# A separate trip length for the tensor engine's chunk loop in the message edge pass

A Trainium2 kernel in raw Bass, reviewed for correctness before it was run.

## The reference

~~~python
import numpy as np
import jax
import jax.numpy as jnp
def _softmax(x, axis=-1):
    return jax.nn.softmax(x, axis=axis)
def _gelu(x):
    return jax.nn.gelu(x, approximate=True)
def _silu(x):
    return jax.nn.silu(x)
def _sigmoid(x):
    return jax.nn.sigmoid(x)
def _layernorm(x, axis=-1, eps=1e-05):
    m = jnp.mean(x, axis=axis, keepdims=True)
    v = jnp.var(x, axis=axis, keepdims=True)
    return (x - m) / jnp.sqrt(v + eps)
def _scatter_add(tgt, idx, src, axis=0):
    return tgt.at[idx].add(src)
def _segment_sum(src, seg, n):
    return jax.ops.segment_sum(src, seg, n)
kernel_name = 'mk_gnn_preln_d4_gnn_r8_5c631a'
def setup_inputs(seed: int=0):
    np.random.seed(seed)
    _w = jnp.asarray
    def _rec_inputs():
        import jax
        import jax.numpy as jnp
        _gk = jax.random.key(seed)
        x = -0.000202 + 1 * jax.random.normal(jax.random.fold_in(_gk, 1), (12500, 64), jnp.float32)
        src = jax.random.randint(jax.random.fold_in(_gk, 2), (200000,), 0, 12500, jnp.int32)
        dst = jax.random.randint(jax.random.fold_in(_gk, 3), (200000,), 0, 12500, jnp.int32)
        _o = jnp.argsort(dst, stable=True)
        src = src[_o]
        dst = dst[_o]
        edge_attr_64 = -8.16379e-05 + 0.999858 * jax.random.normal(jax.random.fold_in(_gk, 12), (200000, 64), jnp.float32)
        edge_weight = jax.random.uniform(jax.random.fold_in(_gk, 14), (200000,), jnp.float32, 0.0, 0.999999)
        edge_weight_n2 = jax.random.uniform(jax.random.fold_in(_gk, 15), (200000,), jnp.float32, 0.0, 0.999999)
        return (x, src, dst, edge_attr_64, edge_weight, edge_weight_n2)
    x, src, dst, edge_attr_64, edge_weight, edge_weight_n2 = _rec_inputs()
    def _L0_gnn_setup():
        import jax, jax.numpy as jnp
        import numpy as np
        N_NODES = 12500
        N_EDGES = 200000
        D = 64
        def _mlp(x, W1, b1, W2, b2):
            return jnp.dot(jax.nn.relu(jnp.dot(x, W1) + b1), W2) + b2
        key = jax.random.key(seed)
        ks = jax.random.split(key, 12)
        s = lambda fan_in: 1.0 / np.sqrt(fan_in)
        return {'node_x': jax.random.normal(ks[0], (N_NODES, D), jnp.float32), 'edge_x': jax.random.normal(ks[1], (N_EDGES, D), jnp.float32), 'sources': jax.random.randint(ks[2], (N_EDGES,), 0, N_NODES), 'targets': jax.random.randint(ks[3], (N_EDGES,), 0, N_NODES), 'msg_W1': jax.random.normal(ks[4], (3 * D, D), jnp.float32) * s(3 * D), 'msg_b1': jnp.zeros((D,), jnp.float32), 'msg_W2': jax.random.normal(ks[5], (D, D), jnp.float32) * s(D), 'msg_b2': jnp.zeros((D,), jnp.float32), 'upd_W1': jax.random.normal(ks[6], (2 * D, D), jnp.float32) * s(2 * D), 'upd_b1': jnp.zeros((D,), jnp.float32), 'upd_W2': jax.random.normal(ks[7], (D, D), jnp.float32) * s(D), 'upd_b2': jnp.zeros((D,), jnp.float32)}
    _L0_gnn_all = _L0_gnn_setup()
    _L0_gnn_in = {k: v for k, v in _L0_gnn_all.items() if k in ('msg_W1', 'msg_b1', 'msg_W2', 'msg_b2', 'upd_W1', 'upd_b1', 'upd_W2', 'upd_b2')}
    del _L0_gnn_all
    def _L1_gnn_setup():
        import jax, jax.numpy as jnp
        import numpy as np
        N, E, D_IN, D_OUT = (8192, 131072, 64, 64)
        EPS = 1e-08
        key = jax.random.key(seed)
        ks = jax.random.split(key, 8)
        h = jax.random.normal(ks[0], (N, D_IN), dtype=jnp.float32)
        edge_index = jax.random.randint(ks[1], (2, E), 0, N, dtype=jnp.int64 if jax.config.jax_enable_x64 else jnp.int32)
        adj_v = jax.random.uniform(ks[2], (E,), dtype=jnp.float32)
        deg_v = jax.random.uniform(ks[3], (E,), dtype=jnp.float32)
        W = jax.random.normal(ks[4], (D_IN, D_OUT), dtype=jnp.float32) / np.sqrt(D_IN)
        b = jax.random.normal(ks[5], (D_OUT,), dtype=jnp.float32) * 0.01
        deg_coeff = jnp.array([0.5, 0.0], dtype=jnp.float32)
        coeff_param = jnp.zeros((3,), dtype=jnp.float32)
        scale_param = 2.0 * jnp.ones((1,), dtype=jnp.float32)
        return {'h': h, 'edge_index': edge_index, 'adj_v': adj_v, 'deg_v': deg_v, 'W': W, 'b': b, 'deg_coeff': deg_coeff, 'coeff_param': coeff_param, 'scale_param': scale_param}
    _L1_gnn_all = _L1_gnn_setup()
    _L1_gnn_in = {k: v for k, v in _L1_gnn_all.items() if k in ('W', 'b', 'deg_coeff', 'coeff_param', 'scale_param')}
    del _L1_gnn_all
    def _L2_gnn_setup():
        import jax, jax.numpy as jnp
        import numpy as np
        N_NODES = 12500
        N_EDGES = 200000
        IN_DIM = 64
        HID_DIM = 64
        def _sage_conv(h, src, dst, W_l, b_l, W_r, num_nodes):
            msgs = h[src]
            agg = jax.ops.segment_sum(msgs, dst, num_segments=num_nodes)
            deg = jax.ops.segment_sum(jnp.ones((src.shape[0],), h.dtype), dst, num_segments=num_nodes)
            mean = agg / jnp.maximum(deg, 1.0)[:, None]
            return mean @ W_l + b_l + h @ W_r
        key = jax.random.key(seed)
        ks = jax.random.split(key, 8)
        s = 1.0 / np.sqrt(IN_DIM)
        return {'x': jax.random.normal(ks[0], (N_NODES, IN_DIM), dtype=jnp.float32), 'edge_index': jax.random.randint(ks[1], (2, N_EDGES), 0, N_NODES, dtype=jnp.int64), 'W1_l': jax.random.normal(ks[2], (IN_DIM, HID_DIM), dtype=jnp.float32) * s, 'b1_l': jnp.zeros((HID_DIM,), dtype=jnp.float32), 'W1_r': jax.random.normal(ks[3], (IN_DIM, HID_DIM), dtype=jnp.float32) * s, 'W2_l': jax.random.normal(ks[4], (HID_DIM, HID_DIM), dtype=jnp.float32) * s, 'b2_l': jnp.zeros((HID_DIM,), dtype=jnp.float32), 'W2_r': jax.random.normal(ks[5], (HID_DIM, HID_DIM), dtype=jnp.float32) * s}
    _L2_gnn_all = _L2_gnn_setup()
    _L2_gnn_in = {k: v for k, v in _L2_gnn_all.items() if k in ('W1_l', 'b1_l', 'W1_r', 'W2_l', 'b2_l', 'W2_r')}
    del _L2_gnn_all
    def _L3_gnn_setup():
        import jax, jax.numpy as jnp
        import numpy as np
        N_NODES = 6250
        N_EDGES = 150000
        IN_FEATS = 64
        OUT_FEATS = 64
        NEG_SLOPE = 0.01
        key = jax.random.key(seed)
        k1, k2, k3, k4, k5, k6 = jax.random.split(key, 6)
        feature = jax.random.normal(k1, (N_NODES, IN_FEATS), dtype=jnp.float32)
        attn_w = jax.random.normal(k2, (2 * IN_FEATS, 1), dtype=jnp.float32) * 0.1
        lin_w = jax.random.normal(k3, (OUT_FEATS, 2 * IN_FEATS), dtype=jnp.float32) * 0.1
        lin_b = jax.random.normal(k4, (OUT_FEATS,), dtype=jnp.float32) * 0.1
        src = jax.random.randint(k5, (N_EDGES,), 0, N_NODES, dtype=jnp.int32)
        dst = jax.random.randint(k6, (N_EDGES,), 0, N_NODES, dtype=jnp.int32)
        return {'feature': feature, 'attn_w': attn_w, 'lin_w': lin_w, 'lin_b': lin_b, 'src': src, 'dst': dst}
    _L3_gnn_all = _L3_gnn_setup()
    _L3_gnn_in = {k: v for k, v in _L3_gnn_all.items() if k in ('attn_w', 'lin_w', 'lin_b')}
    del _L3_gnn_all
    return {'x': x, 'src': src, 'dst': dst, 'edge_attr_64': edge_attr_64, 'edge_weight': edge_weight, 'edge_weight_n2': edge_weight_n2, 'L0_gnn_msg_W1': _L0_gnn_in['msg_W1'], 'L0_gnn_msg_b1': _L0_gnn_in['msg_b1'], 'L0_gnn_msg_W2': _L0_gnn_in['msg_W2'], 'L0_gnn_msg_b2': _L0_gnn_in['msg_b2'], 'L0_gnn_upd_W1': _L0_gnn_in['upd_W1'], 'L0_gnn_upd_b1': _L0_gnn_in['upd_b1'], 'L0_gnn_upd_W2': _L0_gnn_in['upd_W2'], 'L0_gnn_upd_b2': _L0_gnn_in['upd_b2'], 'L1_gnn_W': _L1_gnn_in['W'], 'L1_gnn_b': _L1_gnn_in['b'], 'L1_gnn_deg_coeff': _L1_gnn_in['deg_coeff'], 'L1_gnn_coeff_param': _L1_gnn_in['coeff_param'], 'L1_gnn_scale_param': _L1_gnn_in['scale_param'], 'L2_gnn_W1_l': _L2_gnn_in['W1_l'], 'L2_gnn_b1_l': _L2_gnn_in['b1_l'], 'L2_gnn_W1_r': _L2_gnn_in['W1_r'], 'L2_gnn_W2_l': _L2_gnn_in['W2_l'], 'L2_gnn_b2_l': _L2_gnn_in['b2_l'], 'L2_gnn_W2_r': _L2_gnn_in['W2_r'], 'L3_gnn_attn_w': _L3_gnn_in['attn_w'], 'L3_gnn_lin_w': _L3_gnn_in['lin_w'], 'L3_gnn_lin_b': _L3_gnn_in['lin_b']}
def reference(x, src, dst, edge_attr_64, edge_weight, edge_weight_n2, L0_gnn_msg_W1, L0_gnn_msg_b1, L0_gnn_msg_W2, L0_gnn_msg_b2, L0_gnn_upd_W1, L0_gnn_upd_b1, L0_gnn_upd_W2, L0_gnn_upd_b2, L1_gnn_W, L1_gnn_b, L1_gnn_deg_coeff, L1_gnn_coeff_param, L1_gnn_scale_param, L2_gnn_W1_l, L2_gnn_b1_l, L2_gnn_W1_r, L2_gnn_W2_l, L2_gnn_b2_l, L2_gnn_W2_r, L3_gnn_attn_w, L3_gnn_lin_w, L3_gnn_lin_b):
    import jax
    import jax.numpy as jnp
    def _L0_gnn_ref(node_x, edge_x, sources, targets, msg_W1, msg_b1, msg_W2, msg_b2, upd_W1, upd_b1, upd_W2, upd_b2):
        import jax, jax.numpy as jnp
        import numpy as np
        N_NODES = 12500
        N_EDGES = 200000
        D = 64
        def _mlp(x, W1, b1, W2, b2):
            return jnp.dot(jax.nn.relu(jnp.dot(x, W1) + b1), W2) + b2
        num_nodes = node_x.shape[0]
        source_x = jnp.take(node_x, sources, axis=0)
        target_x = jnp.take(node_x, targets, axis=0)
        message_in = jnp.concatenate((source_x, target_x, edge_x), axis=1)
        message_x = _mlp(message_in, msg_W1, msg_b1, msg_W2, msg_b2)
        agg = jax.ops.segment_sum(message_x, targets, num_segments=num_nodes)
        update_in = jnp.concatenate((agg, node_x), axis=1)
        return _mlp(update_in, upd_W1, upd_b1, upd_W2, upd_b2)
    def _L1_gnn_ref(h, edge_index, adj_v, deg_v, W, b, deg_coeff, coeff_param, scale_param):
        import jax, jax.numpy as jnp
        import numpy as np
        N, E, D_IN, D_OUT = (8192, 131072, 64, 64)
        EPS = 1e-08
        n_nodes = h.shape[0]
        Wh = h @ W + b
        row, col = (edge_index[0], edge_index[1])
        sc = jax.nn.softplus(deg_coeff[0] * deg_v + deg_coeff[1])
        Wr = Wh[row]
        Wc = Wh[col]
        dot = jnp.sum(Wr * Wc, axis=-1)
        nr = jnp.sqrt(jnp.sum(Wr * Wr, axis=-1))
        nc = jnp.sqrt(jnp.sum(Wc * Wc, axis=-1))
        sim = dot / jnp.maximum(nr * nc, EPS)
        sim_pos = jax.nn.relu(sim)
        sim_neg = -jax.nn.relu(-sim)
        no_diag = (row != col).astype(Wh.dtype)
        base = adj_v * sc * no_diag
        prop_pos = jax.ops.segment_sum((base * sim_pos)[:, None] * Wc, row, num_segments=n_nodes)
        prop_neg = jax.ops.segment_sum((base * sim_neg)[:, None] * Wc, row, num_segments=n_nodes)
        coeff = jax.nn.softmax(coeff_param)
        scale = jax.nn.softplus(scale_param)
        return scale * (coeff[0] * prop_pos + coeff[1] * prop_neg + coeff[2] * Wh)
    def _L2_gnn_ref(x, edge_index, W1_l, b1_l, W1_r, W2_l, b2_l, W2_r):
        import jax, jax.numpy as jnp
        import numpy as np
        N_NODES = 12500
        N_EDGES = 200000
        IN_DIM = 64
        HID_DIM = 64
        def _sage_conv(h, src, dst, W_l, b_l, W_r, num_nodes):
            msgs = h[src]
            agg = jax.ops.segment_sum(msgs, dst, num_segments=num_nodes)
            deg = jax.ops.segment_sum(jnp.ones((src.shape[0],), h.dtype), dst, num_segments=num_nodes)
            mean = agg / jnp.maximum(deg, 1.0)[:, None]
            return mean @ W_l + b_l + h @ W_r
        src, dst = (edge_index[0], edge_index[1])
        n = x.shape[0]
        h = jax.nn.relu(_sage_conv(x, src, dst, W1_l, b1_l, W1_r, n))
        out = jax.nn.relu(_sage_conv(h, src, dst, W2_l, b2_l, W2_r, n))
        return out
    def _L3_gnn_ref(feature, attn_w, lin_w, lin_b, src, dst):
        import jax, jax.numpy as jnp
        import numpy as np
        N_NODES = 6250
        N_EDGES = 150000
        IN_FEATS = 64
        OUT_FEATS = 64
        NEG_SLOPE = 0.01
        N = feature.shape[0]
        a_src, a_dst = (attn_w[:IN_FEATS, 0], attn_w[IN_FEATS:, 0])
        e = jax.nn.leaky_relu(feature[src] @ a_src + feature[dst] @ a_dst, negative_slope=NEG_SLOPE)
        emax = jax.ops.segment_max(e, dst, num_segments=N)
        emax = jnp.where(jnp.isfinite(emax), emax, 0.0)
        ex = jnp.exp(e - emax[dst])
        denom = jax.ops.segment_sum(ex, dst, num_segments=N)
        num = jax.ops.segment_sum(ex[:, None] * feature[src], dst, num_segments=N)
        hm = jnp.where(denom[:, None] > 0, num / denom[:, None], 0.0)
        h = jnp.concatenate([feature, hm], axis=1) @ lin_w.T + lin_b
        return jax.nn.relu(h)
    edge_index = jnp.stack([src, dst])
    h = jnp.maximum(_layernorm(x, axis=-1), 0.0)
    x = x + _L0_gnn_ref(h, edge_attr_64, src, dst, L0_gnn_msg_W1, L0_gnn_msg_b1, L0_gnn_msg_W2, L0_gnn_msg_b2, L0_gnn_upd_W1, L0_gnn_upd_b1, L0_gnn_upd_W2, L0_gnn_upd_b2)
    h = jnp.maximum(_layernorm(x, axis=-1), 0.0)
    x = x + _L1_gnn_ref(h, edge_index, edge_weight, edge_weight_n2, L1_gnn_W, L1_gnn_b, L1_gnn_deg_coeff, L1_gnn_coeff_param, L1_gnn_scale_param)
    h = jnp.maximum(_layernorm(x, axis=-1), 0.0)
    x = x + _L2_gnn_ref(h, edge_index, L2_gnn_W1_l, L2_gnn_b1_l, L2_gnn_W1_r, L2_gnn_W2_l, L2_gnn_b2_l, L2_gnn_W2_r)
    h = jnp.maximum(_layernorm(x, axis=-1), 0.0)
    x = x + _L3_gnn_ref(h, L3_gnn_attn_w, L3_gnn_lin_w, L3_gnn_lin_b, src, dst)
    return x
_drawn_inputs = setup_inputs
def setup_inputs(seed=0):
    import zlib
    import numpy as np
    out = dict(_drawn_inputs(seed))
    spreads = {'L0_gnn_msg_b1': (0.0, 0.1),
     'L0_gnn_msg_b2': (0.0, 0.1),
     'L0_gnn_upd_b1': (0.0, 0.336),
     'L0_gnn_upd_b2': (0.0, 0.326),
     'L1_gnn_coeff_param': (0.0, 0.1),
     'L2_gnn_b1_l': (0.0, 0.753),
     'L2_gnn_b2_l': (0.0, 0.539)}
    factors = {'edge_weight_n2': 3.747, 'L1_gnn_b': 5.423, 'L3_gnn_attn_w': 8.0, 'L3_gnn_lin_b': 3.223}
    for name, (base, spread) in spreads.items():
        noise = np.random.default_rng([zlib.crc32(name.encode()), seed]).standard_normal(out[name].shape)
        drawn = base * np.exp(spread * noise) if base else spread * noise
        out[name] = jnp.asarray(drawn.astype(out[name].dtype))
    for name, factor in factors.items():
        out[name] = (out[name] * factor).astype(out[name].dtype)
    return out
~~~

## The kernel before

This version passed the check below.

Parts that the change does not touch are left out, as marked.

~~~python
from contextlib import ExitStack
import concourse.bass as bass
from concourse import mybir
P = 128
D = 64
TPC = 8
CE = P * TPC
U = 8
LEAD = 4
HOTS = 4
KEPT = 2
KRING = 6
EARLY = (2, 3)
GT = 10
XG = 42
NEG = -1.0e30
BIG = 1.0e30
TOP = 96
SB = 256
TG = 30
GE = P * TG
KF = 5
PC = 7
JP = TG // 2
ROUND = 12582912.0
F32 = mybir.dt.float32
I32 = mybir.dt.int32
I16 = mybir.dt.int16
BF16 = mybir.dt.bfloat16
ALU = mybir.AluOpType
ACT = mybir.ActivationFunctionType
AX = mybir.AxisListType.X
class Step:
    def __init__(self, sem):
        self.sem, self.before = sem, 0
    def at(self, g):
        return self.before + g + 1
def gnn_kernel(nc, a, out):
    N, E = a["x"].shape[0], a["src"].shape[0]
    def loop(eng, start, end):
        return nc.Fori(start, end, engines=bass.OrderedEngineSet([eng.engine]), hint_back_edge=True)
    C = -(-E // CE)
    NG = -(-(N + P) // (2 * P * GT)) * 2
    NT = NG * GT
    NPAD = NT * P
    FULL, TAIL = N // P, N % P
    HALF = C // 2
    TWICE = C * CE - E
    assert C % 2 == 0 and C * KEPT % TPC == 0 and HALF <= P and TWICE % TPC == 0 and TAIL and E >= CE and (C - 1) * CE < E
    DUP = TWICE // TPC
    NGR = -(-E // GE)
    NSB = -(-N // SB)
    TWICE_G = NGR * GE - E
    assert NGR % 2 and NSB % 2 and NSB // 2 == 24 and E >= GE
    with ExitStack() as ctx:
        def sb(name, shape, dt=F32):
            return ctx.enter_context(nc.sbuf_tensor(name, shape, dt))
        def sem(name):
            return ctx.enter_context(nc.semaphore(name))
        def dram(name, shape, dt=F32):
            return nc.dram_tensor(name, shape, dt, kind="Internal").ap()
        msg_src = dram("msg_src", (NPAD, D))
        msg_dst = dram("msg_dst", (NPAD, D))
        att = dram("att", (NPAD, 3 * (D + 1)), BF16)
        dst_kept = dram("dst_kept", (P, C * TPC))
        DT = -(-C * TPC // P)
# ... lines 67 to 77 left out
        QUADS = C * KEPT // TPC
        kept_rows = dram("kept_rows", (C, P, KEPT * D))
        soft_dst = dram("soft_dst", (NPAD, 1))
        X = sb("X", [P, NT, D])
# ... lines 82 to 127 left out
        ps = ctx.enter_context(nc.psum_tensor("ps", [P, 8, 512], F32))
        edge_cols = ExitStack()
        dstf = edge_cols.enter_context(nc.sbuf_tensor("dstf", [P, C, TPC], F32))
        srci = edge_cols.enter_context(nc.sbuf_tensor("srci", [P, C, TPC], I32))
# ... lines 132 to 146 left out
        with nc.Block() as block:
# ... lines 148 to 187 left out
            def _(pool):
                pool.memset(ident[:], 0.0).then_inc(s_i, 1)
                pool.memset(lower[:], 1.0).then_inc(s_i, 1)
                pool.iota(iota_f[:], [[1, P]], base=0, channel_multiplier=0, allow_small_or_imprecise_dtypes=True).then_inc(s_i, 1)
                pool.iota(trash[:], [[1, 1]], base=N, channel_multiplier=1, allow_small_or_imprecise_dtypes=True).then_inc(s_i, 1)
                pool.wait_ge(s_i, 4)
                pool.affine_select(out=ident[:], in_=ident[:], compare_op=ALU.not_equal, fill=1.0, base=0,
# ... lines 195 to 200 left out
                pool.memset(ones30[:], 1.0).then_inc(s_i, 1)
                pool.iota(iota256[:], [[1, SB]], base=1, channel_multiplier=0, allow_small_or_imprecise_dtypes=True).then_inc(s_i, 1)
                pool.iota(iota_p1[:], [[P, 2]], base=1, channel_multiplier=1, allow_small_or_imprecise_dtypes=True).then_inc(s_i, 1)
                pool.wait_ge(s_i, 12)
                pool.affine_select(out=upper[:], in_=upper[:], compare_op=ALU.is_gt, fill=0.0, base=0,
# ... lines 206 to 236 left out
        SPAN, PB = 66, 7
        parts = [(b, PB * b, min(PB, GT - PB * b)) for b in range(-(-GT // PB))]
        FIRST, SECOND = 3, 5
# ... lines 240 to 256 left out
        def phase(name, take, plan, rows, early=None, counting=None):
            with ExitStack() as scratch:
                used = []
                def pair(n, shape):
                    return [scratch.enter_context(nc.sbuf_tensor(f"{name}_{n}{k}", shape, F32)) for k in range(2)]
# ... lines 262 to 492 left out
                def groups(eng, plan):
                    def iteration(i, k, hi):
                        for lag, f in plan:
                            s = k - lag
# ... lines 497 to 562 left out
                    dve.memset(acc[:, REC0:half], 0.0).then_inc(s_acc0, 1)
                @block.gpsimd
                def _(pool):
                    pool.memset(acc[:, half:REC1], 0.0).then_inc(s_acc0, 1)
                    pool.memset(acc[:, DST0:DST1], 0.0).then_inc(s_acc0, 1)
        def move_bases(dve, to_start):
            if to_start:
                dve.tensor_copy(base_bc[:], base0[:]).then_inc(s_next, 1)
            else:
                dve.tensor_scalar(base_bc[:], base_bc[:], float(P), float(N), ALU.add, ALU.min).then_inc(s_next, 1)
            dve.drain()
            dve.tensor_copy(base_i[:], base_bc[0:1, :]).then_inc(s_next, 1)
            dve.tensor_scalar(node_of[:], base_bc[:], iota_p1[:, 0:1], -1.0, ALU.add, ALU.add).then_inc(s_next, 1)
            dve.drain()
        def edge_pass(name, stages, src_table, cols, bufs, programs, rows_user, oh_user="sums", win_user="pre",
                      last_stage="acc", win_table=None, wcols=0, wroom=0, edges=False, by_row=None, oht=F32, kept=0, paces=()):
            with ExitStack() as scope:
                S = {n: scope.enter_context(nc.semaphore(f"{name}_{n}")) for n in stages.split()}
                loaded = [scope.enter_context(nc.semaphore(f"{name}_loaded{k}")) for k in range(2)]
                row_in = [scope.enter_context(nc.semaphore(f"{name}_row{k}")) for k in range(2 if by_row is not None else 0)]
                kept_in = [scope.enter_context(nc.semaphore(f"{name}_kept{h}")) for h in range(U if kept else 0)]
                FETCHED = TPC - kept
                def buf(n, shape, dt=F32, k=2):
                    return [scope.enter_context(nc.sbuf_tensor(f"{name}_{n}{i}", shape, dt)) for i in range(k)]
                B = {"G": buf("G", [P, TPC, cols], k=U), "idx": buf("idx", [P, TPC], I32, k=U),
                     "OH": buf("OH", [P, TPC, P], k=HOTS), "drel": buf("drel", [P, TPC])}
                if win_table is not None:
                    B["win"], B["OHT"] = buf("win", [P, wcols + wroom]), buf("OHT", [P, TPC, P], oht)
                if edges:
                    B["edge"] = buf("edge", [P, TPC, D])
                if by_row is not None:
                    B["row"] = buf("row", [P, CE], I16)
                for n, shape, dt, k in bufs:
                    B[n] = buf(n, shape, dt, k)
                load_inc = 16 * ((win_table is not None) + edges)
                with nc.Block() as block:
                    @block.vector
                    def _(dve):
                        if "msg" in B:
                            for m in B["msg"]:
                                dve.memset(m[:, :, D:D + 1], 1.0).then_inc(s_const, 1)
                            n_const[0] += len(B["msg"])
                            dve.wait_ge(s_const, n_const[0])
                        move_bases(dve, True)
                rounds = nc.values_load(rounds_i[0:1, 0:1], min_val=1, max_val=NT)
                with nc.Fori(0, rounds) as r:
                    def at(c, back=0):
                        return c + (1 + U - back)
                    def chunks(eng, *stages):
                        def iteration(i, k, hi):
                            for lag, body in stages:
                                s = k - lag
                                if s < hi and not (isinstance(i, int) and i * U + s < 0):
                                    body((i * U) + s, s % U, i + (s // U + 1), isinstance(i, int) and i * U + s == C - 1)
                        for k in range(U):
                            iteration(0, k, U)
                        with loop(eng, 1, C // U) as i:
                            for k in range(U):
                                iteration(i, k, U)
                        for k in range(C % U + max(lag for lag, _ in stages)):
                            iteration(C // U, k, C % U)
                    def wait_gather(eng, h, turn):
                        if kept:
                            eng.wait_ge(kept_in[h], turn * 16)
                        eng.wait_ge(gathered[h], turn * (16 * FETCHED))
                    def wait_loads(eng, h, turn):
                        eng.wait_ge(loaded[h % 2], turn * (U // 2 * load_inc) + (h // 2 + 1 - U // 2) * load_inc)
                    def wait_row(eng, h, turn):
                        eng.wait_ge(row_in[h % 2], turn * (U // 2 * 16) + (h // 2 + 1 - U // 2) * 16)
                    K = dict(wait_row=wait_row, S=S, B=B, at=at, rows_user=rows_user, oh_user=oh_user, wait_gather=wait_gather, wait_loads=wait_loads, chunks=chunks)
                    def run(eng, key):
                        chunks(eng, *[(lag, lambda c, h, turn, last, f=f: f(K, eng, c, h, turn)) for lag, f in programs[key]])
                    def gather(eng, c, h, turn):
                        eng.wait_ge(S[rows_user], at(c, U))
                        eng.wait_ge(S["idx"], at(c))
                        hold(eng)
                        for j in range(FETCHED):
                            if j % 2 == 0 and paces[j // 2]:
                                user, back = paces[j // 2]
                                if not (isinstance(c, int) and at(c, back) <= 0):
                                    eng.wait_ge(S[user], at(c, back))
                                    hold(eng)
                            gather_tile(eng, h, j)
                    def gather_tile(eng, h, j):
                        eng.indirect_dma_start(B["G"][h][:, j, :], None, src_table, bass.IndirectOffsetOnAxis(
                            ap=B["idx"][h][:, j:j + 1], axis=0)).then_inc(gathered[h], 16)
                    with nc.Block() as block:
                        if load_inc:
                            @block.sync
                            def _(sp):
                                def body(c, h, turn, last):
                                    b = h % 2
                                    if win_table is not None:
                                        first = sp.value_load(base_i[0:1, bass.ds(c, 1)], min_val=0, max_val=N)
                                        sp.wait_ge(S[win_user], at(c, 2))
                                        hold(sp)
                                        with nc.allow_non_contiguous_dma("a window's column"):
                                            sp.dma_start(B["win"][b][:, 0:wcols], win_table[bass.ds(first, P), 0:wcols]).then_inc(loaded[b], 16)
                                    if edges:
                                        sp.wait_ge(S["edge_turned"], at(c, 2))
                                        hold(sp)
                                        lo = E - CE if last else c * CE
                                        rows = a["edge_attr_64"][bass.ds(lo, CE), :].rearrange("(p j) d -> p j d", j=TPC)
                                        sp.dma_start(B["edge"][b][:], rows).then_inc(loaded[b], 16)
                                def load_row(c, h, turn, last):
                                    b = h % 2
                                    sp.wait_ge(S["oht"], at(c, 2))
                                    hold(sp)
                                    with nc.allow_non_contiguous_dma("a row for every partition"):
                                        sp.dma_start(B["row"][b][:], dst_rows[bass.ds(c, 1), :].broadcast_to([P, CE])).then_inc(row_in[b], 16)
                                def load_kept(c, h, turn, last):
                                    sp.wait_ge(S[rows_user], at(c, U))
                                    hold(sp)
                                    sp.dma_start(B["G"][h][:, FETCHED:TPC, :].rearrange("p j d -> p (j d)"), kept_rows[bass.ds(c, 1)].rearrange("o p n -> p (o n)")).then_inc(kept_in[h], 16)
                                chunks(sp, *([(0, load_kept)] if kept else []), (2, body), *([(by_row, load_row)] if by_row is not None else []))
                        @block.gpsimd
                        def _(eng):
                            chunks(eng, (0, lambda c, h, turn, last: gather(eng, c, h, turn)))
                        @block.vector
                        def _(dve):
                            for s in S.values():
                                dve.sem_inc(s, U)
                            run(dve, "dve")
                            dve.wait_ge(S[last_stage], at(C - 1))
                            move_bases(dve, False)
                        @block.scalar
                        def _(act):
                            run(act, "act")
                        @block.tensor
                        def _(pe):
                            run(pe, "pe")
                    with nc.Block() as block:
                        @block.gpsimd
                        def _(eng):
                            landed = [(C // U + (k < C % U)) * (16 * FETCHED) for k in range(U)]
                            for s, n in zip(gathered, landed):
                                eng.wait_ge(s, n)
                            eng.inc_swdge_sem(gathered, landed, mode="sub")
                        @block.sync
                        def _(sp):
                            for s in [*S.values(), *loaded, *kept_in, *row_in, s_held]:
                                sp.sem_clear(s)
        def cols_of(t, c):
            return t[:, bass.ds(c, 1), :].rearrange("p o j -> p (o j)")
        def wide(v, m):
            return v.rearrange("p (j o) -> p j o", o=1).broadcast_to([P, TPC, m])
        iota_all = iota_f[:].rearrange("p (o n) -> p o n", o=1).broadcast_to([P, TPC, P])
        banks = lambda b: ps[:, b:b + 2, :].rearrange("p b q -> p (b q)").rearrange("p (j n) -> p j n", n=P)
        def one_hot(K, dve, c, h, turn):
            S, B, at, b = K["S"], K["B"], K["at"], h % 2
            dve.tensor_scalar(B["drel"][b][:], cols_of(dstf, c), base_bc[:, bass.ds(c, 1)], None, ALU.subtract).then_inc(S["drel"], 1)
            dve.wait_ge(S[K["oh_user"]], at(c, HOTS))
            dve.wait_ge(S["drel"], at(c))
            dve.tensor_tensor(B["OH"][h % HOTS][:], iota_all, wide(B["drel"][b][:], P), ALU.is_equal).then_inc(S["oh"], 1)
        def copy_indices(K, act, c, h, turn):
            S, B, at = K["S"], K["B"], K["at"]
            act.wait_ge(S[K["rows_user"]], at(c, U))
            hold(act)
            act.activation(B["idx"][h][:], cols_of(srci, c), ACT.Copy).then_inc(S["idx"], 1)
        def row_one_hot(K, dve, c, h, turn, user):
            S, B, at, b = K["S"], K["B"], K["at"], h % 2
            K["wait_row"](dve, h, turn)
            dve.wait_ge(S[user], at(c, 2))
            dve.tensor_scalar(B["OHT"][b][:].rearrange("p j n -> p (j n)"), B["row"][b][:], node_of[:, bass.ds(c, 1)], None, ALU.is_equal).then_inc(S["oht"], 1)
        def sum_by_node(K, pe, rows, m, c, h):
            S, B, at = K["S"], K["B"], K["at"]
# ... lines 729 to 739 left out
        def msg_dve_split(K, dve, c, h, turn):
# ... lines 741 to 745 left out
            dve.wait_ge(S["wp_hi"], at(c))
            dve.tensor_tensor(B["wrest"][b][:], B["win"][b][:], hi, ALU.subtract).then_inc(S["wp_rest"], 1)
            dve.wait_ge(S["wp_rest"], at(c))
            dve.tensor_copy(mid, B["wrest"][b][:]).then_inc(S["wp_mid"], 1)
            dve.wait_ge(S["wp_mid"], at(c))
            dve.tensor_tensor(lo, B["wrest"][b][:], mid, ALU.subtract).then_inc(S["wp_lo"], 1)
        def msg_dve(K, dve, c, h, turn):
# ... lines 753 to 755 left out
            K["wait_gather"](dve, h, turn)
            dve.tensor_tensor(B["msg"][b][:, :, 0:D], ps[:, 4 + b, :].rearrange("p (j d) -> p j d", d=D), B["G"][h][:], ALU.add).then_inc(S["summed"], 1)
        def msg_dve_add(K, dve, c, h, turn):
            add_sums(K, dve, D + 1, c, h)
        def msg_act_prep(K, act, c, h, turn):
            S, B, at, b = K["S"], K["B"], K["at"], h % 2
            act.wait_ge(S["edge_turned"], at(c))
            act.wait_ge(S["pre"], at(c, 2))
            act.activation(B["edgeT"][b][:], banks(2)[:, 0:TPC // 2, :], ACT.Copy).then_inc(S["edgeT"], 1)
        def msg_act(K, act, c, h, turn):
            S, B, at, b = K["S"], K["B"], K["at"], h % 2
            act.wait_ge(S["summed"], at(c))
            act.activation(B["msg"][b][:, :, 0:D], B["msg"][b][:, :, 0:D], ACT.Relu).then_inc(S["msg"], 1)
        def msg_pe_prep(K, pe, c, h, turn):
            S, B, at, b = K["S"], K["B"], K["at"], h % 2
            K["wait_loads"](pe, h, turn)
            pe.wait_ge(S["edgeT"], at(c, 1))
            hold(pe)
            for q in range(TPC // 2):
                ins = pe.transpose(banks(2)[:, q, :], B["edge"][b][:, 2 * q:2 * q + 2, :].rearrange("p j d -> p (j d)"), ident[:])
            ins.then_inc(S["edge_turned"], 1)
        def msg_pe(K, pe, c, h, turn):
            S, B, at, b = K["S"], K["B"], K["at"], h % 2
            pe.wait_ge(S["edgeT"], at(c))
            pe.wait_ge(S["oht"], at(c))
            pe.wait_ge(S["wp_lo"], at(c))
            pe.wait_ge(S["summed"], at(c, 2))
            for q in range(TPC // 2):
                pe.matmul(ps[:, 4 + b, 2 * q * D:(2 * q + 2) * D], B["edgeT"][b][:, q, :], w_edge[:], start=True, stop=False)
                for j in (2 * q, 2 * q + 1):
                    for k in range(3):
# ... lines 787 to 804 left out
        def store_kept(pool, q):
            pool.wait_ge(gathered[q % KRING], (q // KRING + 1) * (16 * TPC))
            per = TPC // KEPT
            pool.dma_start(kept_rows[q * per:(q + 1) * per].rearrange("c p n -> p c n"), kept_G[q % KRING].rearrange("p (c j) d -> p c (j d)", j=KEPT)).then_inc(stored[q % KRING], 16)
        def gather_kept(pool, lo, hi):
            for q in range(lo, hi):
# ... lines 811 to 818 left out
        def group_setup():
            with ExitStack() as scope:
                def buf(n, shape, dt=F32):
                    return scope.enter_context(nc.sbuf_tensor("g_" + n, shape, dt))
# ... lines 823 to 826 left out
                made, cut, turned, plus, weighed = (scope.enter_context(nc.semaphore("g_" + n)) for n in ("made", "cut", "turned", "plus", "weighed"))
                with nc.Block() as block:
# ... lines 829 to 836 left out
                    def _(dve):
# ... lines 838 to 853 left out
                        dve.tensor_reduce(lo_hi[:, 0, :], dst, AX, ALU.min)
                        dve.tensor_reduce(lo_hi[:, 1, :], dst, AX, ALU.max).then_inc(made, 1)
                        dve.tensor_tensor(part[:], src[:], dst, ALU.not_equal)
                        dve.wait_ge(plus, 3)
# ... lines 858 to 871 left out
                        dve.tensor_reduce(ends[:, 0:1], ps[0:NGR, 0, 0:P], AX, ALU.min)
                        dve.tensor_reduce(ends[:, 1:2], ps[0:NGR, 1, 0:P], AX, ALU.max).then_inc(made, 1)
                        dve.wait_ge(turned, 2)
                        dve.tensor_copy(gbase0[:], ps[:, 2, 0:NGR])
# ... lines 876 to 925 left out
        def build_slots(name, groups, depth, final):
            with ExitStack() as scope:
                S = {n: scope.enter_context(nc.semaphore(f"{name}_{n}")) for n in
                     "oh fields tot tots carry cnt most prod rank dlo off inside late slot ohslot routed base ids turned rows".split()}
                iota_in = scope.enter_context(nc.semaphore(f"{name}_iota_in"))
                loaded = [scope.enter_context(nc.semaphore(f"{name}_loaded{k}")) for k in range(depth)]
                left = [scope.enter_context(nc.semaphore(f"{name}_left{k}")) for k in range(depth)]
                def buf(n, shape, dt=F32, k=depth):
                    return [scope.enter_context(nc.sbuf_tensor(f"{name}_{n}{i}", shape, dt)) for i in range(k)]
# ... lines 935 to 947 left out
                NB = NSB * TG // 3
                def at(g, back=0):
                    return g + (1 + depth - back)
                def every(eng, *stages):
                    if not isinstance(groups, int):
                        with loop(eng, 0, groups) as i:
# ... lines 954 to 968 left out
                def sp_body(sp, g, b, turn):
                    sp.wait_ge(S["fields"], at(g, depth))
                    hold(sp)
                    sp.dma_start(recb[b][:].rearrange("p k j -> p (k j)"), rec_b[bass.ds(g, 1)].rearrange("o p n -> p (o n)")).then_inc(loaded[b], 16)
                    sp.dma_start(recf[b][:], rec_f[bass.ds(g, 1)].rearrange("o p n -> p (o n)")).then_inc(loaded[b], 16)
                def sp_store(sp, g, b, turn):
                    sp.wait_ge(S["rows"], at(g))
# ... lines 976 to 982 left out
                def dve_body(dve, g, b, turn):
# ... lines 984 to 988 left out
                    else:
                        field, target = lambda k: recb[b][:, k, :], recf[b][:]
                        dve.wait_ge(loaded[b], (turn + 1) * 32)
                    dve.tensor_tensor(oh[b][:], iota_s[:], over_s(field(0), NSB), ALU.is_equal).then_inc(S["oh"], 1)
                    dve.tensor_scalar(dlo[b][:], target, gbase[:, bass.ds(g, 1)], -1.0, ALU.subtract, ALU.subtract).then_inc(S["dlo"], 1)
# ... lines 994 to 1007 left out
                    dve.tensor_tensor(flat(prod[b][:]).rearrange("p (k n) -> p k n", n=NB), ps[:, 1:4, 0:NB], flat(oh[b][:]).rearrange("p (k n) -> p k n", n=NB),
                                      ALU.mult).then_inc(S["prod"], 1)
                    dve.tensor_tensor(cmax[:], cmax[:], ps[:, 7, 256:256 + NSB], ALU.max).then_inc(S["most"], 1)
                    dve.wait_ge(S["prod"], at(g))
                    dve.tensor_reduce(t[b][:, 2, :].rearrange("p (a t) -> p a t", t=2), prod[b][:].rearrange("p a s t -> p a t s"), AX, ALU.add).then_inc(S["rank"], 1)
# ... lines 1013 to 1183 left out
        STEPS, BATCH, RING = NSB // 2 + 1, 5, 5
        QS = -(-NGR // PC)
        W65 = D + 1
        HALVES = 4
        WIN = NGR * 2 * 3 * W65
        def att_slots():
            with ExitStack() as scope:
                S = {n: scope.enter_context(nc.semaphore(f"att_{n}")) for n in
                     "block ohT flip0 flip1 ohs0 ohs1 gathered taken prod dot guard recip sim pos neg weight v hi rest mid lo summed red added".split()}
                rows_in = [scope.enter_context(nc.semaphore(f"att_rows_in{k}")) for k in range(4)]
                win_in = [scope.enter_context(nc.semaphore(f"att_win_in{k}")) for k in range(QS)]
                cols_in = scope.enter_context(nc.semaphore("att_cols_in"))
# ... lines 1196 to 1201 left out
                with nc.Fori(0, rounds) as r:
                    with ExitStack() as inner:
                        def buf(n, shape, dt=F32, k=2):
                            return [inner.enter_context(nc.sbuf_tensor(f"att_{n}{i}", shape, dt)) for i in range(k)]
                        near = acc[:, 0:WIN // 2].bitcast(BF16).rearrange("p (g h k d) -> p g h k d", g=NGR, h=2, k=3)
                        left = acc[:, WIN // 2:NPAD]
                        RW = 2 * PC * P
# ... lines 1209 to 1212 left out
                        V = [keep[:, NGR * NSB + k * PC * D:NGR * NSB + (k + 1) * PC * D].rearrange("p (c d) -> p c d", d=D) for k in range(4)]
# ... lines 1214 to 1398 left out
        def slot_sums(name):
            with ExitStack() as scope:
                S = {n: scope.enter_context(nc.semaphore(f"{name}_{n}")) for n in "ohT ohd gathered taken summed red turned added coff coh csum cadd".split()}
                chunk_in = gathered[0:2]
                rows_in = [scope.enter_context(nc.semaphore(f"{name}_rows_in{k}")) for k in range(RING)]
                cols_in = [scope.enter_context(nc.semaphore(f"{name}_cols_in{k}")) for k in range(2)]
# ... lines 1405 to 1415 left out
                with nc.Fori(0, rounds) as r:
                    with ExitStack() as inner:
                        def buf(n, shape, dt=F32, k=2):
                            return [inner.enter_context(nc.sbuf_tensor(f"{name}_{n}{i}", shape, dt)) for i in range(k)]
# ... lines 1420 to 1597 left out
        def soft_pe_spread(K, pe, c, h, turn):
            S, B, at, b = K["S"], K["B"], K["at"], h % 2
            pe.wait_ge(S["lo"], at(c))
            pe.wait_ge(S["oht"], at(c))
            pe.wait_ge(S["joined"], at(c, 1))
            for j in range(TPC):
                ins = pe.matmul(ps[:, 4, 6 * j:6 * j + 6], B["OHT"][b][:, j, :], B["parts"][b][:], start=True, stop=True)
            ins.then_inc(S["spread"], 1)
        def soft_pe_peaks(K, pe, c, h, turn):
            S, B, at, b = K["S"], K["B"], K["at"], h % 2
            pe.wait_ge(S["peak"], at(c))
            pe.wait_ge(S["top_row"], at(c, 1))
            pe.matmul(ps[0:TOP + 1, 5, b * P:(b + 1) * P], B["win"][b][:, 1:2].broadcast_to([P, TOP + 1]), ident[:], start=True, stop=True).then_inc(S["peaks"], 1)
        def soft_pe_scores(K, pe, c, h, turn):
            S, B, at, b = K["S"], K["B"], K["at"], h % 2
# ... lines 1613 to 1619 left out
        def soft_pe_ratio(K, pe, c, h, turn):
            S, B, at, b = K["S"], K["B"], K["at"], h % 2
            pe.wait_ge(S["ratio"], at(c))
            pe.wait_ge(S["acc"], at(c, 2))
            pe.matmul(ratios(b), ones65[:], B["ab"][b][:], start=True, stop=True).then_inc(S["rows"], 1)
        def soft_pe_sum(K, pe, c, h, turn):
            pe.wait_ge(K["S"]["msg"], K["at"](c))
            sum_by_node(K, pe, lambda j: K["B"]["msg"][h % 2][:, j, :], D + 1, c, h)
        def soft_dve_top(K, dve, c, h, turn):
# ... lines 1629 to 1638 left out
            dve.wait_ge(S["u"], at(c))
            dve.scalar_tensor_tensor(win[:, 1:2], q[:, 1:2], 0.01, q[:, 1:2], ALU.mult, ALU.max).then_inc(S["peak"], 1)
            hi, mid, lo = (B["parts"][b][:, 2 * k:2 * k + 2] for k in range(3))
            dve.wait_ge(S["spread"], at(c, 2))
# ... lines 1643 to 1650 left out
        def soft_dve_row(K, dve, c, h, turn):
# ... lines 1652 to 1657 left out
            dve.tensor_tensor(B["apart"][b][:], best, peaks, ALU.subtract).then_inc(S["apart"], 1)
            dve.tensor_tensor(best, best, peaks, ALU.max).then_inc(S["top_row"], 1)
            dve.wait_ge(S["apart"], at(c))
            dve.wait_ge(S["rows"], at(c, 2))
            dve.tensor_scalar(B["ab"][b][0:1, 0:P], B["apart"][b][:], 0.0, None, ALU.min)
            dve.tensor_scalar(B["ab"][b][0:1, P:2 * P], B["apart"][b][:], -1.0, 0.0, ALU.mult, ALU.min).then_inc(S["less"], 1)
        def soft_dve_score(K, dve, c, h, turn):
# ... lines 1665 to 1672 left out
            dve.wait_ge(S["e1"], at(c))
            dve.scalar_tensor_tensor(e[:, 1], e[:, 0], 0.01, e[:, 0], ALU.mult, ALU.max).then_inc(S["e2"], 1)
            dve.wait_ge(S["e2"], at(c))
            dve.tensor_tensor(e[:, 2], e[:, 1], sp2[:, 1], ALU.subtract).then_inc(S["e3"], 1)
# ... lines 1677 to 1702 left out
        count_s = counts.enter_context(nc.sbuf_tensor("count_s", [P, JP, NSB, 2], BF16))
        count_slot = counts.enter_context(nc.sbuf_tensor("count_slot", [P, JP, P, 2], BF16))
        s_counted = sem("counted")
        def count_tiles(pool):
            pool.iota(count_s[:], [[0, JP], [1, NSB], [0, 2]], base=0, channel_multiplier=0, allow_small_or_imprecise_dtypes=True).then_inc(s_counted, 1)
            pool.iota(count_slot[:], [[0, JP], [1, P], [0, 2]], base=1, channel_multiplier=0, allow_small_or_imprecise_dtypes=True).then_inc(s_counted, 1)
            pool.wait_ge(s_counted, 2)
        phase("enter", None, {"v": [(0, "xc"), (0, "var"), (1, "own"), (0, "h"), (1, "dst_row")],
# ... lines 1711 to 1715 left out
        rows_made = turned_rows.enter_context(nc.sbuf_tensor("rows_made", [P, DT, P], I16))
# ... lines 1717 to 1722 left out
        with nc.Block() as block:
# ... lines 1724 to 1741 left out
            def _(dve):
# ... lines 1743 to 1745 left out
                dve.tensor_reduce(lo_hi[:, 0, :], dstf[:], AX, ALU.min).then_inc(c_v, 1)
                dve.tensor_reduce(lo_hi[:, 1, :], dstf[:], AX, ALU.max).then_inc(c_v, 1)
                dve.tensor_copy(coef[:, 6:7], coef[:, 5:6]).then_inc(c_v, 1)
                dve.wait_ge(c_v, 4)
                dve.scalar_tensor_tensor(coef[:, 7:8], coef[:, 6:7], -1.0, coef[:, 6:7], ALU.mult, ALU.min).then_inc(c_v, 1)
                dve.tensor_reduce(coef[:, 8:9], coef[:, 2:5], AX, ALU.max).then_inc(c_v, 1)
                dve.wait_ge(c_v, 6)
                dve.tensor_scalar(coef[:, 2:5], coef[:, 2:5], coef[:, 8:9], None, ALU.subtract).then_inc(c_v, 1)
                dve.wait_ge(c_a, 3)
                dve.scalar_tensor_tensor(coef[:, 6:7], coef[:, 6:7], 0.0, coef[:, 7:8], ALU.max, ALU.add).then_inc(c_v, 1)
                dve.tensor_reduce(coef[:, 8:9], coef[:, 10:13], AX, ALU.add).then_inc(c_v, 1)
                dve.wait_ge(c_v, 9)
# ... lines 1758 to 1763 left out
                for k in range(4):
                    dve.tensor_reduce(small[0:HALF, 2 + k:3 + k], ps[0:HALF, k, 0:P], AX,
                                      (ALU.min, ALU.max)[k // 2]).then_inc(c_v, 1)
                dve.tensor_copy(w_msg2T[:], ps[0:D, 4, 0:D + 1]).then_inc(c_v, 1)
                dve.tensor_copy(w_own[0:D, 0:D], ps[0:D, 5, 0:D]).then_inc(c_v, 1)
                dve.tensor_copy(w_hm[0:D, 0:D], ps[0:D, 6, 0:D]).then_inc(c_v, 1)
                dve.wait_ge(c_p, 2)
                for k in range(4):
                    dst = (base_bc[:], hi_bc)[k // 2]
                    dve.tensor_copy(dst[:, (k % 2) * HALF:(k % 2 + 1) * HALF], ps[:, k, 0:HALF]).then_inc(c_v, 1)
                dve.tensor_copy(w_fold[:, 0:D], ps[0:D + 1, 7, 0:D]).then_inc(c_v, 1)
                dve.wait_ge(c_v, 24)
# ... lines 1776 to 1778 left out
                dve.wait_ge(c_v, 26)
                dve.tensor_reduce(small[:, 6:7], hi_bc, AX, ALU.max).then_inc(c_v, 1)
                dve.tensor_scalar(lim, iota_f[:, 0:NT], float(P), None, ALU.mult).then_inc(c_v, 1)
                dve.wait_ge(c_v, 28)
# ... lines 1783 to 1800 left out
            def _(pe):
# ... lines 1802 to 1808 left out
                for k in range(4):
                    pe.matmul(ps[:, k, 0:HALF], bc(small[0:HALF, 2 + k:3 + k], [HALF, P]), ident[0:HALF, 0:HALF],
                              start=True, stop=True)
                pe.matmul(ps[0:D + 1, 7, 0:D], w_msg2T[:], w_upd1[:], start=True, stop=True).then_inc(c_p, 1)
                pe.wait_ge(c_v, 24)
                for k in range(DT):
                    n = min(P, C * TPC - k * P)
                    ins = pe.transpose(ps[0:n, k // 4, k % 4 * P:(k % 4 + 1) * P], dstf[:].rearrange("p c j -> p (c j)")[:, k * P:k * P + n], ident[:])
                    if k % 4 == 3 or k == DT - 1:
                        ins.then_inc(s_row_turn, 1)
        turned_rows.close()
        group_setup()
        build_slots("slots", NGR, 2, True)
        counts.close()
        zero_records()
        edge_pass("msg", "drel oh idx oht edge_turned edgeT wp_hi wp_rest wp_mid wp_lo pre summed msg sums acc", msg_src, D,
                  [("edgeT", [2 * D, TPC // 2, P], F32, 2), ("msg", [P, TPC, D + 1], F32, 2),
                   ("winp", [P, 3 * D], BF16, 2), ("wrest", [P, D], F32, 2)],
                  {"dve": [(LEAD, one_hot), (LEAD + 1, msg_dve_split), (LEAD + 2, msg_dve), (LEAD + 3, msg_dve_add)], "act": [(0, copy_indices), (LEAD + 1, msg_act_prep), (LEAD + 2, msg_act)],
                   "pe": [(LEAD + 1, msg_pe_prep), (LEAD + 2, msg_pe), (LEAD + 3, msg_pe_sum)]},
                  rows_user="summed", win_user="wp_rest", win_table=msg_dst, wcols=D, edges=True, by_row=2, oht=BF16, kept=KEPT,
                  paces=(("sums", U), ("edge_turned", U - 3), ("pre", U - 2)))
        edge_cols.close()
        tables = ExitStack()
        T = tables.enter_context(nc.sbuf_tensor("T", [P, NT, 3 * (D + 1)], BF16))
        phase("after_msg", "msg", {"v": [(4, "rest"), (2, "xc"), (1, "z"), (2, "var"), (2, "h"), (3, "wh"), (1, "x_msg"), (3, "norm2"), (4, "lo")],
                                   "a": [(2, "square"), (2, "std"), (0, "sums"), (2, "hT"), (1, "zT"), (4, "mid"), (3, "wh_square"), (3, "norm"), (3, "hi")],
                                   "p": [(1, "mean"), (2, "turned"), (1, "z_turned"), (3, "own"), (1, "upd")]},
              [(att, "T", 3 * (D + 1), "pieces", 4)])
        att_slots()
        chunks_kept = ExitStack()
        chunk_src = chunks_kept.enter_context(nc.sbuf_tensor("chunk_src", [P, XG, TPC], I32))
        chunk_dst = chunks_kept.enter_context(nc.sbuf_tensor("chunk_dst", [P, XG, TPC], F32))
        chunk_iota = chunks_kept.enter_context(nc.sbuf_tensor("chunk_iota", [P, TPC // 2, P, 2], BF16))
        first_edge = XG * GE - (C - XG) * CE
        whole, part = first_edge // CE, first_edge % CE // TPC
# ... lines 1845 to 1871 left out
        dstf = edge_cols.enter_context(nc.sbuf_tensor("dstf_again", [P, C, TPC], F32))
        srci = edge_cols.enter_context(nc.sbuf_tensor("srci_again", [P, C, TPC], I32))
# ... lines 1874 to 1895 left out
        with nc.Block() as block:
            @block.sync
            def _(sp):
                sp.dma_start(out[0:FULL * P].rearrange("(t p) d -> p t d", p=P), X[:, 0:FULL, :]).then_inc(s_out, 16)
                sp.dma_start(out[FULL * P:N], X[0:TAIL, FULL, :]).then_inc(s_out, 16)
                sp.wait_ge(s_out, 32)
def kernel(**inputs):
# ... lines 1903 to 1908 left out
    for name, v in inputs.items():
        v = _np.ascontiguousarray(v)
        arrays[name] = v
        aps[name] = nc.dram_tensor(name, v.shape, _mybir.dt.from_np(v.dtype), kind="ExternalInput").ap()
    out = nc.dram_tensor("result", inputs["x"].shape, F32, kind="ExternalOutput").ap()
# ... lines 1914 to 1917 left out
~~~

## The change

The tensor engine's software-pipelined loop in the message pass now handles four chunks per trip instead of eight, so its unrolled body is about half as long. `chunks`, `run` and `wait_loads` take a `per` argument, and `edge_pass` takes `pe_turns`, which defaults to `U`; every other engine and pass keeps eight. Four is a multiple of `HOTS` and of 2, so the ring indices `h % HOTS` and `h % 2` still name the same buffers, and the new assert records this.

~~~diff
--- before.py
+++ after.py
@@ -9,8 +9,9 @@
 LEAD = 4
 HOTS = 4
 KEPT = 2
 KRING = 6
+PE_TURNS = 4
 EARLY = (2, 3)
 GT = 10
 XG = 42
 NEG = -1.0e30
@@ -45,9 +46,9 @@
     NPAD = NT * P
     FULL, TAIL = N // P, N % P
     HALF = C // 2
     TWICE = C * CE - E
-    assert C % 2 == 0 and C * KEPT % TPC == 0 and HALF <= P and TWICE % TPC == 0 and TAIL and E >= CE and (C - 1) * CE < E
+    assert C % 2 == 0 and PE_TURNS % HOTS == 0 and C * KEPT % TPC == 0 and HALF <= P and TWICE % TPC == 0 and TAIL and E >= CE and (C - 1) * CE < E
     DUP = TWICE // TPC
     NGR = -(-E // GE)
     NSB = -(-N // SB)
     TWICE_G = NGR * GE - E
@@ -574,9 +575,9 @@
             dve.tensor_copy(base_i[:], base_bc[0:1, :]).then_inc(s_next, 1)
             dve.tensor_scalar(node_of[:], base_bc[:], iota_p1[:, 0:1], -1.0, ALU.add, ALU.add).then_inc(s_next, 1)
             dve.drain()
         def edge_pass(name, stages, src_table, cols, bufs, programs, rows_user, oh_user="sums", win_user="pre",
-                      last_stage="acc", win_table=None, wcols=0, wroom=0, edges=False, by_row=None, oht=F32, kept=0, paces=()):
+                      last_stage="acc", win_table=None, wcols=0, wroom=0, edges=False, by_row=None, pe_turns=U, oht=F32, kept=0, paces=()):
             with ExitStack() as scope:
                 S = {n: scope.enter_context(nc.semaphore(f"{name}_{n}")) for n in stages.split()}
                 loaded = [scope.enter_context(nc.semaphore(f"{name}_loaded{k}")) for k in range(2)]
                 row_in = [scope.enter_context(nc.semaphore(f"{name}_row{k}")) for k in range(2 if by_row is not None else 0)]
@@ -607,32 +608,32 @@
                 rounds = nc.values_load(rounds_i[0:1, 0:1], min_val=1, max_val=NT)
                 with nc.Fori(0, rounds) as r:
                     def at(c, back=0):
                         return c + (1 + U - back)
-                    def chunks(eng, *stages):
+                    def chunks(eng, *stages, per=U):
                         def iteration(i, k, hi):
                             for lag, body in stages:
                                 s = k - lag
-                                if s < hi and not (isinstance(i, int) and i * U + s < 0):
-                                    body((i * U) + s, s % U, i + (s // U + 1), isinstance(i, int) and i * U + s == C - 1)
-                        for k in range(U):
-                            iteration(0, k, U)
-                        with loop(eng, 1, C // U) as i:
-                            for k in range(U):
-                                iteration(i, k, U)
-                        for k in range(C % U + max(lag for lag, _ in stages)):
-                            iteration(C // U, k, C % U)
+                                if s < hi and not (isinstance(i, int) and i * per + s < 0):
+                                    body((i * per) + s, s % per, i + (s // per + 1), isinstance(i, int) and i * per + s == C - 1)
+                        for k in range(per):
+                            iteration(0, k, per)
+                        with loop(eng, 1, C // per) as i:
+                            for k in range(per):
+                                iteration(i, k, per)
+                        for k in range(C % per + max(lag for lag, _ in stages)):
+                            iteration(C // per, k, C % per)
                     def wait_gather(eng, h, turn):
                         if kept:
                             eng.wait_ge(kept_in[h], turn * 16)
                         eng.wait_ge(gathered[h], turn * (16 * FETCHED))
-                    def wait_loads(eng, h, turn):
-                        eng.wait_ge(loaded[h % 2], turn * (U // 2 * load_inc) + (h // 2 + 1 - U // 2) * load_inc)
+                    def wait_loads(eng, h, turn, per=U):
+                        eng.wait_ge(loaded[h % 2], turn * (per // 2 * load_inc) + (h // 2 + 1 - per // 2) * load_inc)
                     def wait_row(eng, h, turn):
                         eng.wait_ge(row_in[h % 2], turn * (U // 2 * 16) + (h // 2 + 1 - U // 2) * 16)
                     K = dict(wait_row=wait_row, S=S, B=B, at=at, rows_user=rows_user, oh_user=oh_user, wait_gather=wait_gather, wait_loads=wait_loads, chunks=chunks)
-                    def run(eng, key):
-                        chunks(eng, *[(lag, lambda c, h, turn, last, f=f: f(K, eng, c, h, turn)) for lag, f in programs[key]])
+                    def run(eng, key, per=U):
+                        chunks(eng, *[(lag, lambda c, h, turn, last, f=f: f(K, eng, c, h, turn)) for lag, f in programs[key]], per=per)
                     def gather(eng, c, h, turn):
                         eng.wait_ge(S[rows_user], at(c, U))
                         eng.wait_ge(S["idx"], at(c))
                         hold(eng)
@@ -689,9 +690,9 @@
                         def _(act):
                             run(act, "act")
                         @block.tensor
                         def _(pe):
-                            run(pe, "pe")
+                            run(pe, "pe", pe_turns)
                     with nc.Block() as block:
                         @block.gpsimd
                         def _(eng):
                             landed = [(C // U + (k < C % U)) * (16 * FETCHED) for k in range(U)]
@@ -767,9 +768,9 @@
             act.wait_ge(S["summed"], at(c))
             act.activation(B["msg"][b][:, :, 0:D], B["msg"][b][:, :, 0:D], ACT.Relu).then_inc(S["msg"], 1)
         def msg_pe_prep(K, pe, c, h, turn):
             S, B, at, b = K["S"], K["B"], K["at"], h % 2
-            K["wait_loads"](pe, h, turn)
+            K["wait_loads"](pe, h, turn, PE_TURNS)
             pe.wait_ge(S["edgeT"], at(c, 1))
             hold(pe)
             for q in range(TPC // 2):
                 ins = pe.transpose(banks(2)[:, q, :], B["edge"][b][:, 2 * q:2 * q + 2, :].rearrange("p j d -> p (j d)"), ident[:])
@@ -1825,9 +1826,9 @@
                   [("edgeT", [2 * D, TPC // 2, P], F32, 2), ("msg", [P, TPC, D + 1], F32, 2),
                    ("winp", [P, 3 * D], BF16, 2), ("wrest", [P, D], F32, 2)],
                   {"dve": [(LEAD, one_hot), (LEAD + 1, msg_dve_split), (LEAD + 2, msg_dve), (LEAD + 3, msg_dve_add)], "act": [(0, copy_indices), (LEAD + 1, msg_act_prep), (LEAD + 2, msg_act)],
                    "pe": [(LEAD + 1, msg_pe_prep), (LEAD + 2, msg_pe), (LEAD + 3, msg_pe_sum)]},
-                  rows_user="summed", win_user="wp_rest", win_table=msg_dst, wcols=D, edges=True, by_row=2, oht=BF16, kept=KEPT,
+                  rows_user="summed", win_user="wp_rest", win_table=msg_dst, wcols=D, edges=True, by_row=2, pe_turns=PE_TURNS, oht=BF16, kept=KEPT,
                   paces=(("sums", U), ("edge_turned", U - 3), ("pre", U - 2)))
         edge_cols.close()
         tables = ExitStack()
         T = tables.enter_context(nc.sbuf_tensor("T", [P, NT, 3 * (D + 1)], BF16))
~~~

## The check

The check is the build for the chip, then a run in the instruction-level simulator with its race detector on. The run must end, and the outputs must be finite and agree with the reference within bounds. The ways it can end:

A. it passes
B. a data race: two accesses to the same memory (SBUF, PSUM or DRAM) that nothing orders, a PSUM bank conflict among them
C. a semaphore race: a wait that different increments can meet, or an increment or clear that is not ordered with a wait and can change what the wait sees
D. deadlock or hang: instructions wait on each other for ever, whether the build finds the cycle, the simulator stops, or the run times out
E. NaN or inf turns up in an output or on the way
F. wrong values: finite, but they differ from the reference by more than the check allows
G. a read of memory that was never written or still holds another tile's data, or an access out of bounds
H. the build refuses the kernel: no space, an operand or instruction that the hardware rules do not allow, or a check of the builder such as low-precision accumulation
I. the chip stops the program with an error

## The review, before the run

**Geometry.** E = 200000 and CE = 1024 give C = 196. With `per=4`, C // per = 49 and C % per = 0. The PE stages have lags 5, 6 and 7 (`LEAD + 1` to `LEAD + 3`).

**Ring indices, safe.** For c >= 0, s % 4 agrees with c modulo 2 and modulo `HOTS` = 4. No PE stage shown uses `h` modulo 8, and in the message pass `wait_gather` belongs to DVE.

**`wait_loads`, safe for real chunks.** With turn = c//4 + 1 and h = c % 4, the target is (c//2 + 1) * load_inc, with load_inc = 32. That equals the old target.

**Epilogue, safe.** `iteration(49, k, 0)` for k in 0..6 gives prep chunks 191..195, and the other two stages also end at 195.

**Start of the loop, least trusted.** The guard is `not (isinstance(i, int) and i * per + s < 0)`. It can only drop chunks when `i` is a Python int, that is, in the prologue and epilogue. Inside `with loop(eng, 1, C // per) as i`, `i` is a run-time value and nothing is dropped.

With per = 8 and lag at most 7, the smallest chunk in trip 1 is 8 - 7 = 1. With per = 4 it is 4 - 7 = -3. Trip 1 therefore emits `msg_pe_prep` for c = -1, `msg_pe` for c = -2 and -1, and `msg_pe_sum` for c = -3, -2 and -1. The prologue emits no PE work, since k - 5 is at most -2. Totals per round are 197, 198 and 199 bodies instead of 196 each.

**Do waits hold the extra bodies back?** Those visible do not, because DVE primes every stage semaphore with `dve.sem_inc(s, U)` = 8.
- prep(-1): s = -5, h = 3, turn = 0. The `loaded[1]` target is 0 * 64 + (1 + 1 - 2) * 32 = 0. The `edgeT` target is at(-1, 1) = 7. Both pass.
- msg_pe(-2): `edgeT`, `oht` and `wp_lo` need 7, and `summed` needs at(-2, 2) = 5. All pass.
- sum(-3): `msg` needs 6, which passes.

**Consequences.**
- prep(-1) transposes `B["edge"][1]` before any load of it. The load of chunk 1 into that buffer waits for `edge_turned` >= at(1, 2) = 8, which priming alone meets. The PE read and the DMA write are unordered.
- prep(-1) raises `edge_turned` to 9. ACT's `msg_act_prep(0)` waits for at(0) = 9, so it can read bank 2 after the extra transposes. PE's prep(0) waits for `edgeT` >= at(0, 1) = 8, also met by priming, and writes bank 2. Nothing orders that read and write. The Trainium skill's PSUM page says two engines on the same bank and quadrant at once collide and return wrong data.
- Later edge loads are released one chunk early: chunk 3 waits for `edge_turned` >= 10, reached by prep(0) instead of prep(1), so it may overwrite `edge[1]` under prep(1).
- `pre` ends two counts ahead and `sums` three ahead. Their consumers, such as OHT reuse and the waits on `S["sums"]`, are released early.
- msg_pe(-2) and the extra sums read edgeT, OHT, winp, OH and most of msg before this pass fills them.

**Deadlock.** Every extra increment only releases waiters earlier, and visible wait targets stay non-negative. The final `S[last_stage]` wait counts DVE work. A hang is unlikely.

**Semaphore clears.** They sit in a following Block, so the extra PE increments should not cross them. The increments on each affected stage semaphore come from PE in order after priming, so the fault is in data ordering more than in a contested wait.

**Build.** The PE bodies shown use `c` only inside `at`, so a negative chunk makes no negative address there. The new assert holds (4 % 4 = 0) and does not relate lag to `per`. The soft pass keeps `pe_turns=U`.

**Which failure shows first.** The extra PE reads come earliest in time, from buffers unfilled in this pass. Their SBUF may hold finite bytes from freed tensors, so an uninitialised read is the main rival. If that read is allowed, the race detector meets the unordered write to `edge[1]` or bank 2. Without a detector the sums would be wrong.

Chances: A 3%, B 62%, C 6%, D 4%, E 4%, F 4%, G 15%, H 1%, I 1%.

Forecast: B

## The result

The version read memory that it had not written, or went out of bounds.

~~~text
RuntimeError: Attempt to read data for sbuf tensor msg_edgeT0 (id: 134) accessed memory that's potentially conflicting with
  - slots_fields0 (line 935, 
~~~

## The repair

A later version passed the same check. Against the failing version:

~~~diff
--- before.py
+++ after.py
@@ -609,21 +609,22 @@
                 with nc.Fori(0, rounds) as r:
                     def at(c, back=0):
                         return c + (1 + U - back)
                     def chunks(eng, *stages, per=U):
                         def iteration(i, k, hi):
                             for lag, body in stages:
                                 s = k - lag
                                 if s < hi and not (isinstance(i, int) and i * per + s < 0):
                                     body((i * per) + s, s % per, i + (s // per + 1), isinstance(i, int) and i * per + s == C - 1)
-                        for k in range(per):
-                            iteration(0, k, per)
-                        with loop(eng, 1, C // per) as i:
+                        unrolled = -(-max(lag for lag, _ in stages) // per) or 1
+                        for k in range(unrolled * per):
+                            iteration(k // per, k % per, U)
+                        with loop(eng, unrolled, C // per) as i:
                             for k in range(per):
                                 iteration(i, k, per)
                         for k in range(C % per + max(lag for lag, _ in stages)):
                             iteration(C // per, k, C % per)
                     def wait_gather(eng, h, turn):
                         if kept:
                             eng.wait_ge(kept_in[h], turn * 16)
                         eng.wait_ge(gathered[h], turn * (16 * FETCHED))
                     def wait_loads(eng, h, turn, per=U):
~~~

## Why

**The fault.** `chunks` drops negative chunk numbers only when the trip number is a Python integer: `s < hi and not (isinstance(i, int) and i * per + s < 0)`. In `with loop(eng, 1, C // per) as i`, `i` is a run-time value, so nothing is dropped. Starting that loop at 1 is sound only if the largest lag is at most `per`. With `per=U` = 8 and a largest lag of `LEAD + 3` = 7, the first looped trip reaches down to 8 - 7 = 1. The change passes 4 for the tensor engine and leaves the start at 1, so it reaches 4 - 7 = -3.

The prologue, four positions long, emits no PE body, because `k - 5` is at most -2. The first looped trip (`i` = 1, `k` = 0) then runs, in stage order:
- `msg_pe_prep` for chunk -1;
- `msg_pe` for chunk -2;
- `msg_pe_sum` for chunk -3.

**How the message arises.** `msg_pe` for chunk -2 has s = 0 - 6 = -6, h = -6 % 4 = 2 and b = 0, so its matmul reads `B["edgeT"][0]`, the `msg_edgeT0` of the message. Its waits are `edgeT`, `oht` and `wp_lo` >= 7 and `summed` >= 5. `dve.sem_inc(s, U)` raises every stage semaphore to 8, so none of them holds it.

The first writer of `edgeT0` in this pass is `msg_act_prep` for chunk 0. It waits for `edge_turned` >= 9, which the extra `msg_pe_prep` supplies just before that matmul on the same queue. The matmul does not wait for the write. In the first round the bytes still belong to `slots_fields0`, a buffer of `build_slots`, whose scope closed before `edge_pass` allocated its own. The simulator refused the read.

No later `msg_pe` fits. Chunk 0 waits for `edgeT` >= 9, which only the ACT copy can supply. Chunk -1 uses `edgeT1`.

**The repair.** `unrolled = -(-max(lag for lag, _ in stages) // per) or 1` gives ceil(7/4) = 2 for the tensor engine. Two trips are emitted in Python through `iteration(k // per, k % per, U)`, where the guard does drop negative chunks. `loop(eng, unrolled, C // per)` then starts at 2, and its smallest chunk is 8 - 7 = 1. Each PE stage runs its 196 real chunks and no others. Chunk 0 of the prep stage keeps its numbers: s = -4, h = 0, turn = 1.

This is a cure. The extra reads, and the extra increments of `edge_turned`, `pre` and `sums`, are gone rather than hidden, and the later version passed the same check.

For the other engines of the message pass, with `per` = 8, the formula gives 1: ceil(7/8) = 1, and a largest lag of 0 reaches 1 through `or 1`. Their loops are unchanged. Passing `U` instead of `per` as `hi` in the prologue has no effect, since `s` never exceeds `per - 1` there. The `wait_loads` change played no part; its targets for real chunks match the old ones.

**Not settled.** The message is cut off and names no instruction; the reader follows from the code. Why the earlier extra transpose of `B["edge"][1]` was not reported first is not shown. Whether the unordered accesses would have been reported next was not run.

## On a chip

By the code, yes (not run): the extra `edge_turned` increment lets `msg_act_prep` start one chunk early, so ACT may copy bank 2 before or while PE writes the right chunk into it, which gives wrong message sums. The Trainium skill's PSUM page adds that two engines in the same bank and quadrant at once raise `PSUM_COLLISION` and return wrong data. The stale read of `edgeT0` raises no error by itself on anything shown.

## The review in hindsight

The review named the cause and chose another letter. The deciding step was right: "Inside `with loop(eng, 1, C // per) as i`, `i` is a run-time value and nothing is dropped", with 4 - 7 = -3 and the per-stage count of extra bodies. It even listed `edgeT` among the buffers that `msg_pe(-2)` reads unfilled.

The choice went wrong at "Their SBUF may hold finite bytes from freed tensors, so an uninitialised read is the main rival. If that read is allowed". It said the reads come earliest, yet gave them 15% against 62%, without deciding whether bytes of a freed tensor may be read.

The code had the order. `edge_pass` allocates `edgeT` in its own `ExitStack` after the one in `build_slots` has closed. `msg_pe(-2)` needs only primed counts, while the first write of `edgeT0` cannot start until `msg_pe_prep(-1)` has raised `edge_turned` to 9. So the read was free to come before any write of that buffer, and a check made at the read can speak before an unordered pair is complete.

## What to carry to other kernels

When the trip length of a software-pipelined loop shrinks, compare the largest stage lag with the new length: the first run-time trip must start where trip number times length minus lag is not negative. A guard that tests `isinstance(i, int)` does not protect a trip whose number is a run-time value. Where semaphores are primed, look at what the primed counts let a surplus body do: here it read a fresh buffer, laid over a freed tensor, before the first write, and that read was refused before any race was reported.
